# A change to a kernel

A Trainium2 kernel in raw Bass. Each change is traced through the code before it is run; then its result is given, and at the end why.

## The inputs

From the reference program:

~~~python
kernel_name = 'mk_adaln_d2_jaxref_r8_d7e0b1'
~~~

The reference program's inputs, by name, type and shape:

~~~text
L0_attn_x: float32 [1, 2048, 128]
L0_attn_W_q: float32 [128, 128]
L0_attn_W_dkv: float32 [128, 32]
L0_attn_W_uk: float32 [32, 128]
L0_attn_W_uv: float32 [32, 128]
L0_attn_W_o: float32 [128, 128]
L0_attn_ln_gamma: float32 [32]
L0_attn_ln_beta: float32 [32]
L0_ffn_Wr: float32 [8, 128]
L0_ffn_W1: float32 [8, 128, 512]
L0_ffn_W2: float32 [8, 512, 128]
L0_c: float32 [1, 128]
L0_wmod: float32 [128, 768]
L1_attn_Wq: float32 [16, 8, 8]
L1_attn_Wk: float32 [16, 8, 8]
L1_attn_Wv: float32 [16, 8, 8]
L1_attn_Wo: float32 [128, 128]
L1_ffn_gate_w: float32 [8, 128]
L1_ffn_expert_gate: float32 [8, 352, 128]
L1_ffn_expert_up: float32 [8, 352, 128]
L1_ffn_expert_down: float32 [8, 128, 352]
L1_ffn_shared_gate: float32 [352, 128]
L1_ffn_shared_up: float32 [352, 128]
L1_ffn_shared_down: float32 [128, 352]
L1_c: float32 [1, 128]
L1_wmod: float32 [128, 768]
~~~

## The kernel

This version passes the check below. Parts that the changes do not touch are left out, as marked.

~~~python
import numpy as np
import concourse.bass as bass
from concourse import mybir
from concourse.alu_op_type import AluOpType as ALU
from contextlib import ExitStack
F32 = mybir.dt.float32
BF = mybir.dt.bfloat16
U32 = mybir.dt.uint32
I32 = mybir.dt.int32
ACT = mybir.ActivationFunctionType
AX = mybir.AxisListType
P = 128
T = 2048
D = 128
H, HD = 16, 8
TILES = T // P
CH = 512
NC4 = T // CH
TPC = CH // P
# ... lines 20 to 25 stand in the diff
GH = 4
NG = H // GH
SHIFT0 = 96
MXBUF = 3
RTILES1 = 2 * T // P + E8 - 1
SLOTS = RTILES1 + 1
ROWS1 = SLOTS * P
F16 = mybir.dt.float16
C_ID, C_MN, C_MT, C_UP, C_BD, C_I8, C_IT, C_TH, C_IL, C_TK, C_TR, C_RS, C_IH, C_W = 0, 128, 256, 384, 512, 640, 648, 688, 704, 832, 864, 904, 1032, 1072
# ... lines 35 to 52 left out
def schedule():
# ... lines 54 to 71 left out
    while k < len(base) or s < NST or norms:
        b = len(rot) % MXBUF
        if norms and norms[0][0] <= pe or (k == len(base) and s == NST):
            _, kind, x = norms.pop(0)
# ... lines 76 to 133 left out
ORDER, ROT, _ = schedule()
# ... lines 135 to 137 left out
class Count:
    def __init__(self, sem):
        self.sem, self.value = sem, 0
# ... lines 141 to 143 left out
def open_first(nc, m, dram):
    with ExitStack() as ctx:
        sb = lambda n, s, d=F32: ctx.enter_context(nc.sbuf_tensor(n, s, d))
        free_q, free_k = (t[1][:].bitcast(F32).rearrange("p j t -> p (j t)") for t in (m.QS, m.KS))
        xn, hT = free_q[:, 0:T].rearrange("p (b d) -> p b d", d=D), free_q[:, T:2 * T]
# ... lines 149 to 156 left out
        ln = LayerNorm(nc, ctx, m, 0, xn)
        parts, bank = m.parts, m.bank
# ... lines 159 to 163 left out
        silu_done, bc_done, cols_ready, rows_ready, rows_out = (m.sem(n) for n in ("silu_done", "bc_done", "cols_ready", "rows_ready", "rows_out"))
        gates, modc_ready, weights_ready = Count(m.sem("gates_chain")), Count(m.sem("modc_ready")), m.sem("weights_ready")
# ... lines 166 to 181 left out
        with nc.Block() as block:
            @block.sync
            def _(sp):
# ... lines 185 to 211 left out
            def _(pe):
                def turn(c):
                    if c >= 2:
                        pe.wait_ge(ht_ready, c - 1)
                    ln.wait_chunk(pe, c)
                    for t4 in range(TPC):
                        mm = pe.transpose(bank[1 + c % 2][:, t4 * P:(t4 + 1) * P], xn[:, c * TPC + t4], m.consts[:, C_ID:C_ID + P])
                    mm.then_inc(turned, 1)
# ... lines 220 to 284 left out
            def _(act):
# ... lines 286 to 298 left out
                def split(n):
                    hi(n)
                    if n:
                        mid(n - 1)
# ... lines 303 to 322 left out
                for c in range(NC4):
                    act.wait_ge(latT_turned, c + 1)
                    act.activation(latT[:, cols(c)], bank[1 + c % 2][0:LAT], ACT.Identity, bias=m.lngb[:, 1:2],
                                   scale=m.lngb[:, 0:1]).then_inc(latT_ready, 1)
# ... lines 327 to 452 left out
class LayerNorm:
    def __init__(self, nc, ctx, m, n, xn):
        self.xn, self.taken = xn, 0
        self.roots = (0, NC4, NC4 + 1, 2 * NC4 + 1)[n]
        sb = lambda name, s: ctx.enter_context(nc.sbuf_tensor(f"{name}_ln{n}", s, F32))
        self.m, self.base = m, n * NC4
        self.st, self.mv = sb("st", [P, TILES, 6]), sb("mv", [P, TILES, 2])
        self.a, self.root, self.y, self.t, self.shift = (sb(k, [P, TILES]) for k in "a root y t shift".split())
        self.chain, self.var_ready, self.root_done, self.xn_ready = m.ln_chain, m.sem("ln_var"), m.sem("ln_root"), m.sem("ln_xn")
        self.shift_ready, self.shifts = m.sem("ln_shift"), n // 2 * NC4
# ... lines 463 to 495 left out
def open_second(nc, m, dram):
    with ExitStack() as ctx:
        sb = lambda name, s, d=F32: ctx.enter_context(nc.sbuf_tensor(f"{name}_pj1", s, d))
        hT, xn, got = sb("hT", [P, T]), sb("xn", [P, TILES, D]), sb("got", [P, TILES, 2, D])
        res = [sb(f"res{i}", [P, CH]) for i in range(2)]
        ln = LayerNorm(nc, ctx, m, 2, xn)
        parts, bank = m.parts, m.bank
# ... lines 503 to 505 left out
        turned, ht_ready, v_ready, v_out, proj_ready, hi_done, r_done, mid_done, lo_done = (m.sem("pj1_" + k) for k in names)
        product = lambda n: bank[4 + n % 4]
        cols = lambda c: slice(c * CH, (c + 1) * CH)
        with nc.Block() as block:
            @block.sync
            def _(sp):
                load_rows(sp, m, 0, dram, got)
                clear_shift(sp, m, dram, 0, m.sem("first_in0"))
                for c in range(2):
                    for i in range(2):
                        sp.wait_ge(lo_done, 2 * c + i + 1)
                        store(sp, m, 1, dram, i, cols(c), m.sem(f"stored{c}"))
                    if c == 0:
                        sp.wait_ge(m.sem("stored0"), 16 * 3)
                        load_q(sp, m, 1, dram, 0, cols(0), m.sem("first_in0"))
                        load_k(sp, m, 1, dram, 0, cols(0), m.sem("first_in0"))
                for i in range(2):
                    sp.wait_ge(lo_done, NS - 1 + i)
                    store(sp, m, 1, dram, i, slice(T // 2, T), m.sem("stored2"))
            @block.tensor
            def _(pe):
                def turn(c):
                    ln.wait_chunk(pe, c)
                    if c >= 2:
                        pe.wait_ge(ht_ready, c - 1)
                    for t4 in range(TPC):
                        mm = pe.transpose(bank[c % 2][:, t4 * P:(t4 + 1) * P], xn[:, c * TPC + t4], m.consts[:, C_ID:C_ID + P])
                    mm.then_inc(turned, 1)
# ... lines 534 to 615 left out
            def _(g):
                for n, (i, c) in enumerate(steps):
                    g.wait_ge(mid_done, n + 1)
                    g.tensor_tensor(parts[i][:, 2, cols(c)], res[n % 2][:], parts[i][:, 1, cols(c)], ALU.subtract).then_inc(lo_done, 1)
# ... lines 620 to 623 left out
def store(sp, m, L, dram, i, cols, done):
    dst = bass.AP(dram[f"{('q_parts', 'k_parts')[i]}{L}"].tensor, cols.start, [[T, P], [P * T, 3], [1, cols.stop - cols.start]])
    sp.dma_start(dst, m.parts[i][:, :, cols]).then_inc(done, 16)
# ... lines 627 to 673 left out
def attention(nc, m, L, dram, weight_loads, ln):
    with ExitStack() as ctx:
        sb = lambda name, s, d=F32: ctx.enter_context(nc.sbuf_tensor(f"{name}_at{L}", s, d))
# ... lines 677 to 704 left out
        with nc.Block() as block:
            @block.sync
            def _(sp):
# ... lines 708 to 726 left out
            def _(g):
# ... lines 728 to 752 left out
            def _(pe):
# ... lines 754 to 826 left out
                for item in ORDER:
# ... lines 828 to 831 left out
                    else:
                        _, s, half = item
# ... lines 834 to 838 left out
            def _(act):
# ... lines 840 to 844 left out
                for s, (g, Q, kb) in enumerate(STEPS):
                    off = step_off(s)
                    act.wait_ge(av_done, SB + s + 1)
                    for half in range(2):
                        act.wait_ge(st_ready[half], SB + s + 1)
                        act.activation(probs[:, s % 2, 2 * half:2 * half + 2, off:CH], st[half][:, :, off:CH], ACT.Exp,
                                       scale=SCALE).then_inc(exp_done[half], 1)
# ... lines 852 to 855 left out
            def _(v):
                if L == 0:
                    v.sem_inc(mx_free, MXBUF)
                for k, (kind, x) in enumerate(ROT):
# ... lines 860 to 879 left out
                    elif kind == "turn":
                        if x >= 4:
                            v.wait_ge(shift_set[x % 4], 16 * (L * (NU // 4) + x // 4))
                        v.tensor_copy(shrow[:, x % 4, :], buf[:].bitcast(BF)[0:2 * GH, 0:CH]).then_inc(shift_row, 1)
# ... lines 884 to 887 left out
                    elif kind == "out":
                        xs = m.x[:, x * TPC:(x + 1) * TPC].rearrange("p b d -> p (b d)")
                        v.tensor_tensor(xs, xs, buf[:], ALU.add).then_inc(mx_free, 1)
                        v.wait_ge(mx_free, RB + k + 1 + MXBUF)
                        ln.stats(v, x)
                    else:
                        g, Q = UNITS[x]
                        sums = buf[:].rearrange("p (q j c) -> p q j c", j=GH, c=32)
                        v.reciprocal(rec[:, x % 2], sums[:, :, :, HD]).then_inc(rec_ready, 1)
# ... lines 897 to 903 stand in the diff
        S3 = [P, TILES, E8]
        eq, cand, sel2 = (sb(k, S3) for k in "eq cand sel2".split())
        m1, m2, ix, sm, dif, ex = (sb(k, [P, TILES]) for k in "m1 m2 ix sm dif ex".split())
        both, run, based, rank = sb("both", [P, E8, TILES]), sb("run", [P, E8, TILES]), sb("based", [P, E8, TILES]), sb("rank", S3)
        shifted = sb("shifted", S3)
        ohs, ranked = sb("ohs", [P, 2, TILES, E8]), sb("ranked", [P, 2, TILES, E8])
        oh1, oh2 = ohs[:, 0], ohs[:, 1]
        slot, hi, lo = (sb(k, [P, 2 * TILES]) for k in "slot hi lo".split())
# ... lines 912 to 916 left out
        reach, zero8, ones = sb("reach", [P, 40]), sb("zero8", [P, P]), sb("ones", [P, P])
        xn = m.rows[:]
        ln.xn = xn
        lo_ready, hi_ready, found_ready = (m.sem("rt_" + n) for n in "lo hi found".split())
        grid = sb("grid", [P, 40, E8])
        turned, ht_ready, logits_ready, counted = (m.sem("rt_" + n) for n in "turned ht logits counted".split())
        both_ready, exp_in, exp_out, token_ready = (m.sem("rt_" + n) for n in "both exp_in exp_out token".split())
# ... lines 924 to 931 left out
        with nc.Block() as block:
            @block.sync
            def _(sp):
                for c in range(NC4):
                    ln.wait_chunk(sp, c)
                    sp.dma_start(dram[f"table{L}"].rearrange("(b p) d -> p b d", p=P)[:, c * TPC:(c + 1) * TPC],
                                 m.rows[:, c * TPC:(c + 1) * TPC]).then_inc(m.sem("rt_stored"), 16)
            @block.tensor
            def _(pe):
                def turn(c):
                    ln.wait_chunk(pe, c)
                    for t4 in range(TPC):
                        mm = pe.transpose(m.bank[c][:, t4 * P:(t4 + 1) * P], xn[:, c * TPC + t4], C[:, C_ID:C_ID + P])
                    mm.then_inc(turned, 1)
                turn(0)
                for c in range(NC4):
                    if c + 1 < NC4:
                        turn(c + 1)
                    pe.wait_ge(ht_ready, s4 + c + 1)
                    for b in range(c * TPC, (c + 1) * TPC):
                        mm = pe.matmul(m.bank[4][:, b * E8:(b + 1) * E8], hT[:, b * P:(b + 1) * P], m.wr[L], start=True, stop=True)
                mm.then_inc(logits_ready, 1)
                if shared:
                    shared.products(pe, 0, 2)
# ... lines 956 to 977 stand in the diff
                for c in range(NC4):
                    act.wait_ge(turned, s4 + c + 1)
                    act.activation(hT[:, c * CH:(c + 1) * CH], m.bank[c][:], ACT.Identity, bias=m.modc[:, 4 * L + 2:4 * L + 3],
                                   scale=m.modc[:, 4 * L + 3:4 * L + 4]).then_inc(ht_ready, 1)
                act.wait_ge(exp_in, L + 1)
                if L == 0:
                    act.activation(ex[:], dif[:], ACT.Exp).then_inc(exp_out, 1)
                else:
                    act.activation(f2(shifted[:]), f2(shifted[:]), ACT.Exp)
# ... lines 987 to 992 stand in the diff
                for c in range(NC4):
                    ln.normalise(v, c)
                v.memset(ones[:], 1.).then_inc(both_ready, 1)
                v.memset(zero8[:], 0.).then_inc(k.sem, 1)
                v.tensor_copy(m.iota[:], C[:, C_IL:C_IL + P]).then_inc(k.sem, 1)
                own = lambda n=1: v.wait_ge(k.sem, k.next(n))
                own(2)
                v.wait_ge(logits_ready, L + 1)
                for src, top, oh in ((val, m1, oh1), (sel2[:], m2, oh2)):
                    v.tensor_reduce(top[:], src, AX.X, ALU.max).then_inc(k.sem, 1)
# ... lines 1003 to 1005 left out
                    v.tensor_tensor(cand[:], eq[:], iota, ALU.mult).then_inc(k.sem, 1)
                    own()
                    v.tensor_reduce(ix[:], cand[:], AX.X, ALU.min).then_inc(k.sem, 1)
# ... lines 1009 to 1011 left out
                    if top is m1:
                        v.scalar_tensor_tensor(sel2[:], oh1, NEG, val, ALU.mult, ALU.add).then_inc(k.sem, 1)
# ... lines 1014 to 1024 left out
                if L == 1:
# ... lines 1026 to 1035 left out
                    v.scalar_tensor_tensor(based[:], base[:].unsqueeze(2).to_broadcast([P, E8, TILES]), float(P), run[:], ALU.mult, ALU.add).then_inc(k.sem, 1)
                    own()
                    total = based
                v.tensor_tensor(rank[:], total[:].rearrange("p e b -> p b e"), counts[:, 0:P].rearrange("p (e b) -> p b e", b=TILES), ALU.add).then_inc(k.sem, 1)
                own()
                v.tensor_tensor(ranked[:].rearrange("p i b e -> p i (b e)"), ohs[:].rearrange("p i b e -> p i (b e)"),
                                f2(rank[:]).unsqueeze(1).to_broadcast([P, 2, P]), ALU.mult).then_inc(k.sem, 1)
                own()
                v.tensor_reduce(slot[:], ranked[:].rearrange("p i b e -> p (i b) e"), AX.X, ALU.add).then_inc(k.sem, 1)
# ... lines 1045 to 1050 left out
                own()
                v.tensor_tensor(hi[:], slot[:], lo[:], ALU.subtract).then_inc(k.sem, 1)
                own()
                S32 = [P, 2 * TILES, SLOTS]
                v.tensor_tensor(is_hi[:], C[:, C_IH:C_IH + SLOTS].unsqueeze(1).to_broadcast(S32), hi[:].unsqueeze(2).to_broadcast(S32),
                                ALU.is_equal).then_inc(hi_ready, 1)
                for t in range(2 * TILES):
# ... lines 1058 to 1063 stand in the diff
                v.scalar_tensor_tensor(empty[:], found[0], 0., C[:, C_TR:C_TR + SLOTS], ALU.is_equal, ALU.mult).then_inc(k.sem, 1)
                own(2)
                v.scalar_tensor_tensor(row[:], found[0], 2., second[:], ALU.mult, ALU.add).then_inc(k.sem, 1)
                own()
                v.scalar_tensor_tensor(m.dest[:], row[:], -2., empty[:], ALU.add, ALU.add).then_inc(m.sem("rt_dest"), 1)
                v.wait_ge(exp_out, L + 1)
                if L == 0:
                    v.tensor_scalar(sm[:], ex[:], 1., None, ALU.add).then_inc(k.sem, 1)
                    own()
                else:
                    v.tensor_reduce(sm[:], shifted[:], AX.X, ALU.add).then_inc(k.sem, 1)
                    own()
                    v.tensor_scalar(sm[:], sm[:], 1e-20, 1., ALU.mult, ALU.add).then_inc(k.sem, 1)
                    own()
                    v.tensor_tensor(sm[:], sm[:], ex[:], ALU.add).then_inc(k.sem, 1)
                    own()
                    v.tensor_tensor(grid[:], C[:, C_IT:C_IT + 40].unsqueeze(2).to_broadcast([P, 40, E8]),
                                    texp[:].unsqueeze(1).to_broadcast([P, 40, E8]), ALU.is_ge).then_inc(k.sem, 1)
# ... lines 1082 to 1105 stand in the diff
    g.indirect_dma_start(out=dram[f"eo{L}"], out_offset=bass.IndirectOffsetOnAxis(ap=m.dest[:, n:n + 1], axis=0),
                         in_=rows, in_offset=None).then_inc(done, 16)
class SharedExpert:
    BANKS = (7, 6, 0, 2)
    def __init__(self, m, gw, uw, dw):
        self.m, self.gw, self.uw, self.dw = m, gw, uw, dw
        free = [q[:].bitcast(F32).rearrange("p j t -> p (j t)") for q in (m.QS[0], m.QS[1], m.KS[0])]
        place = lambda k: free[k // 8][:, k % 8 * CH:(k % 8 + 1) * CH]
        self.hid, self.up = [place(2 * n) for n in range(3 * NC4)], [place(2 * n + 1) for n in range(3 * NC4)]
        (self.gu_ready, self.act_out, self.hid_ready, self.down_ready, self.x_done, self.folded) = (
            m.sem("sh_" + n) for n in "gu act_out hid down x folded".split())
    def products(self, pe, first, last):
        m, S = self.m, E8
        for n in range(first, last):
            c, f = divmod(n, 3)
            o, w = BLOCKS1[f]
            if n >= 2:
                pe.wait_ge(self.act_out, 2 * (n - 1))
            for z, wt in enumerate((self.gw, self.uw)):
                mm = pe.matmul(m.bank[2 * (n % 2) + z][0:w], wt[:, S, o:o + w], m.hT[:, c * CH:(c + 1) * CH], start=True, stop=True)
            mm.then_inc(self.gu_ready, 1)
    def down(self, pe, c):
        m, S = self.m, E8
        pe.wait_ge(self.folded, 1)
        pe.wait_ge(self.hid_ready, 3 * c + 3)
        if c >= 2:
            pe.wait_ge(self.act_out, 2 * (9 + c))
        for t4 in range(TPC):
            for f, (o, w) in enumerate(BLOCKS1):
                mm = pe.matmul(m.bank[self.BANKS[c]][:, t4 * P:(t4 + 1) * P], self.hid[3 * c + f][0:w, t4 * P:(t4 + 1) * P],
                               self.dw[0:w, S, f], start=f == 0, stop=f == 2)
        mm.then_inc(self.down_ready, 1)
    def on_act(self, act):
        for n in range(3 * NC4):
            w = BLOCKS1[n % 3][1]
            act.wait_ge(self.gu_ready, n + 1)
            act.activation(self.hid[n][0:w], self.m.bank[2 * (n % 2)][0:w], ACT.Silu).then_inc(self.act_out, 1)
            act.copy(self.up[n][0:w], self.m.bank[2 * (n % 2) + 1][0:w]).then_inc(self.act_out, 1)
# ... lines 1144 to 1357 stand in the diff
        added, written = m.sem("cb_added"), m.sem("cb_written")
        with nc.Block() as block:
            @block.vector
            def _(v):
                for c in range(NC4):
                    add_rows(v, m, 1, c, got)
            @block.scalar
            def _(act):
                for c in range(NC4):
                    scale_rows(act, m, 1, c, got)
            @block.sync
            def _(sp):
                load_rows(sp, m, 1, dram, got)
                for c in range(NC4):
                    sp.wait_ge(added, (TPC + 1) * (NC4 + c + 1))
                    sp.dma_start(out[0].rearrange("(b p) d -> p b d", p=P)[:, c * TPC:(c + 1) * TPC], m.x[:, c * TPC:(c + 1) * TPC]).then_inc(written, 16)
                sp.wait_ge(written, 16 * NC4)
class Memory:
    def __init__(self, nc, ctx):
        sb = lambda n, s, d=F32: ctx.enter_context(nc.sbuf_tensor(n, s, d))
        self.sems = {}
        self.new_sem = lambda n: ctx.enter_context(nc.semaphore(n))
        self.x, self.vall = sb("x", [P, TILES, D]), sb("vall", [P, TILES, D])
# ... lines 1381 to 1390 left out
        self.consts, self.wq, self.wdkv = at["consts"], at["wq0"], at["wdkv"]
# ... lines 1392 to 1396 left out
        self.modc, self.gates = sb("modc", [P, 8]), sb("gates", [P, 4, D])
        self.iota = sb("iota", [P, P], F16)
        self.token, self.dest, self.share = sb("token", [P, SLOTS], U32), sb("dest", [P, SLOTS], U32), sb("share", [P, 2, TILES])
        self.tile_expert = sb("tile_expert", [P, 40], I32)
        self.st = [ctx.enter_context(nc.psum_tensor(f"st{i}", [P, 2, CH], F32)) for i in range(2)]
        self.mxb = [ctx.enter_context(nc.psum_tensor(f"mx{i}", [P, CH], F32)) for i in range(MXBUF)]
        self.avb = ctx.enter_context(nc.psum_tensor("av", [P, CH], F32))
        self.bank = [self.st[0][:, 0], self.st[0][:, 1], self.st[1][:, 0], self.st[1][:, 1]] + [b[:] for b in self.mxb] + [self.avb[:]]
        self.ln_chain, self.pj_chain, self.rt_chain = (Count(self.sem(n)) for n in ("ln_chain", "pj_chain", "rt_chain"))
        self.weights_total = 0
    def sem(self, name):
        if name not in self.sems:
            self.sems[name] = self.new_sem(name)
        return self.sems[name]
def adaln_two_layers(nc, *aps):
    dram = dict(zip(INPUTS, aps))
    out = aps[-1]
    for L in range(2):
# ... lines 1415 to 1417 left out
        dram[f"eo{L}"] = nc.dram_tensor(f"eo{L}", [2 * T + (0, ROWS1)[L], D], F32).ap()
    with ExitStack() as ctx:
        m = Memory(nc, ctx)
        open_first(nc, m, dram)
        for L in range(2):
            if L:
                open_second(nc, m, dram)
            with ExitStack() as wctx:
                if L == 0:
                    w1 = m.weights[:, 0:E8 * FF0].rearrange("p (e f) -> p e f", f=FF0)
                    w2 = m.weights[:, E8 * FF0:2 * E8 * FF0].rearrange("p (k d) -> p k d", d=D)
                    weight_loads = [(w1[:, e], dram["w1"][e]) for e in range(E8)] + [
                        (w2[:, 4 * e:4 * e + 4], dram["w2"][e].rearrange("(k p) d -> p k d", p=P)) for e in range(E8)]
                else:
                    n1 = (E8 + 1) * FF1
                    gw, uw = (m.weights[:, i * n1:(i + 1) * n1].rearrange("p (e f) -> p e f", f=FF1) for i in range(2))
                    dw = m.weights[:, 2 * n1:2 * n1 + (E8 + 1) * 3 * D].rearrange("p (e k d) -> p e k d", k=3, d=D)
                    weight_loads = [(dst[:, 3 * z:3 * z + 3], dram[key][:, 3 * z:3 * z + 3])
                                    for z in range(3) for dst, key in ((gw, "gw"), (uw, "uw"), (dw, "dw"))]
                m.weights_total += len(weight_loads)
                ln = LayerNorm(nc, wctx, m, 2 * L + 1, None)
# ... lines 1439 to 1451 stand in the diff
    a = {k: np.asarray(v) for k, v in i.items()}
    q = np.arange(P)
    consts = np.zeros((P, C_W), np.float32)
    consts[:, C_ID:C_ID + P] = np.eye(P)
    consts[:, C_MN:C_MN + P] = np.where(q[None, :] <= q[:, None], 0, NEG)
    consts[:, C_MT:C_MT + P] = np.where(q[:, None] <= q[None, :], 0, NEG)
    consts[:, C_UP:C_UP + P] = np.where(q[:, None] < q[None, :], 0, -1)
    consts[:, C_RS:C_RS + P] = q[None, :] % TILES > 0
# ... lines 1460 to 1465 left out
    consts[:, C_TK:C_TK + 2 * TILES] = np.tile(P * np.arange(TILES), 2)[None, :] + q[:, None] + 1
# ... lines 1467 to 1473 left out
    dw = np.zeros((E8 + 1, 3 * P, D), np.float32)
    dw[:E8, :FF1] = a["L1_ffn_expert_down"].transpose(0, 2, 1)
    dw[E8, :FF1] = a["L1_ffn_shared_down"].T
    both = lambda e, s: np.concatenate([a[e], a[s][None]]).transpose(2, 0, 1)
# ... lines 1478 to 1490 left out
def kernel(**inputs):
# ... lines 1492 to 1496 left out
    for name in INPUTS:
        a = np.ascontiguousarray(laid[name])
        arrays[f"in_{name}_dram"] = a
        args.append(nc.dram_tensor(f"in_{name}_dram", a.shape, mybir.dt.from_np(a.dtype), kind="ExternalInput").ap())
    args.append(nc.dram_tensor("out_0_dram", (1, T, D), F32, kind="ExternalOutput").ap())
# ... lines 1502 to 1504 left out
~~~

## The check

Each version is built for the chip and then run in the instruction-level simulator with its race detector on. The run must end, and the outputs must be finite and agree with the reference within bounds. A version can fail by a data race, a semaphore race, a deadlock, NaN or inf, wrong values, a read of memory that it has not written, or a refusal by the build. The simulator fills memory that was never written with NaN and refuses most reads of bytes that still belong to an earlier tile.

## Change 1, to the kernel above

~~~diff
--- before.py
+++ after.py
@@ -20,6 +20,8 @@
 LAT = 32
 E8 = 8
 FF0, FF1 = 512, 352
+FB0, FB1 = FF0 // P, 3
+TAKEN1 = 12
 EPS = 1e-5
 NEG = -1e30
 SCALE = float(1 / np.sqrt(np.float32(HD)))
@@ -897,7 +899,7 @@
                         v.wait_ge(rec_ready, UB + x + 1)
                         v.tensor_tensor(att[:, TPC * Q:TPC * Q + TPC, GH * g:GH * g + GH], sums[:, :, :, 0:HD],
                                         rec[:, x % 2].unsqueeze(3).to_broadcast([P, TPC, GH, HD]), ALU.mult).then_inc(mx_free, 1)
-def route(nc, m, L, dram, ln, shared=None):
+def route(nc, m, L, dram, ln, experts, shared=None):
     with ExitStack() as ctx:
         sb = lambda name, s, d=F32: ctx.enter_context(nc.sbuf_tensor(f"{name}_rt{L}", s, d))
         hT = m.hT
@@ -956,22 +958,27 @@
                 pe.wait_ge(both_ready, 2 * L + 2)
                 pe.matmul(counts[:, 0:P], C[:, C_UP:C_UP + P], f2(both[:]), start=True, stop=True)
                 pe.matmul(counts[:, P:2 * P], ones[:], f2(both[:]), start=True, stop=True).then_inc(counted, 1)
-                if shared:
-                    shared.products(pe, 2, 7)
-                pe.wait_ge(hi_ready, L + 1)
-                for t8 in range(4):
-                    if shared:
-                        shared.products(pe, 7 + t8, 8 + t8)
+                def inverse(t8):
                     pe.wait_ge(lo_ready, L * 4 + t8 + 1)
                     for t in range(8 * t8, 8 * t8 + 8):
                         mm = pe.matmul(found[0], told[:, t], is_hi[:, t], start=t == 0, stop=t == 2 * TILES - 1, skip_group_check=True)
                         if t >= TILES:
                             mm = pe.matmul(found[1], told[:, t], is_hi[:, t], start=t == TILES, stop=t == 2 * TILES - 1, skip_group_check=True)
-                mm.then_inc(found_ready, 1)
+                    return mm
                 if shared:
-                    shared.products(pe, 11, 12)
+                    shared.products(pe, 2, 6)
+                pe.wait_ge(hi_ready, L + 1)
+                inverse(0)
+                if shared:
+                    shared.products(pe, 6, 7)
+                inverse(1)
+                inverse(2)
+                inverse(3).then_inc(found_ready, 1)
+                if shared:
+                    shared.products(pe, 7, 12)
                     for c in range(NC4):
                         shared.down(pe, c)
+                experts.on_tensor(pe)
             @block.scalar
             def _(act):
                 ln.take_root(act)
@@ -987,6 +994,7 @@
                     act.activation(ex[:], dif[:], ACT.Exp).then_inc(exp_out, 1)
                 if shared:
                     shared.on_act(act)
+                experts.on_act(act)
             @block.vector
             def _(v):
                 ln.invert(v)
@@ -1058,6 +1066,8 @@
                     ins = v.tensor_scalar(told[:, t], m.iota[:], lo[:, t:t + 1], C[:, C_TK + t:C_TK + t + 1], ALU.is_equal, ALU.mult)
                     if t % 8 == 7:
                         ins.then_inc(lo_ready, 1)
+                if shared:
+                    shared.hidden(v, 0, 6)
                 v.wait_ge(found_ready, L + 1)
                 v.tensor_scalar(m.token[:], found[0], -1., 0., ALU.add, ALU.max).then_inc(token_ready, 1)
                 v.tensor_scalar(second[:], found[1], 0., None, ALU.is_gt).then_inc(k.sem, 1)
@@ -1082,24 +1092,24 @@
                     own()
                     v.tensor_reduce(reach[:], grid[:], AX.X, ALU.add).then_inc(k.sem, 1)
                     own()
-                    v.tensor_scalar(m.tile_expert[:], reach[:], float(E8 - 1), None, ALU.min).then_inc(k.sem, 1)
-                    own()
+                    v.tensor_scalar(m.tile_expert[:], reach[:], float(E8 - 1), None, ALU.min).then_inc(m.sem("rt_experts"), 1)
                 v.reciprocal(m.share[:, 0], sm[:]).then_inc(k.sem, 1)
                 own()
                 v.tensor_tensor(m.share[:, 1], ex[:], m.share[:, 0], ALU.mult).then_inc(k.sem, 1)
                 own()
                 if shared:
-                    shared.on_vector(v)
+                    shared.hidden(v, 6, 3 * NC4)
+                    shared.add(v)
+                experts.on_vector(v)
             @block.gpsimd
             def _(g):
                 if shared:
                     shared.on_pool(g)
                 g.wait_ge(m.sem("rt_stored"), 16 * NC4 * (L + 1))
                 g.wait_ge(token_ready, L + 1)
-                for n in range(TPC):
-                    take(g, m, L, dram, n)
+                experts.on_pool(g)
 def take(g, m, L, dram, n):
-    e, t4 = (n % 4, 0) if L else (n // TPC % 4, n % TPC)
+    e, t4 = (n % TAKEN1, 0) if L else (n // TPC % 4, n % TPC)
     g.indirect_dma_start(out=m.got[e][:, t4], out_offset=None, in_=dram[f"table{L}"],
                          in_offset=bass.IndirectOffsetOnAxis(ap=m.token[:, n:n + 1], axis=0)).then_inc(m.sem(f"f{L}_taken{e}"), 16)
 def put(g, m, L, dram, n, rows, done):
@@ -1144,214 +1154,198 @@
     def on_pool(self, g):
         down = self.dw[:, E8]
         g.tensor_tensor(down, down, self.m.gates[:, 3:4, :].to_broadcast([P, 3, D]), ALU.mult).then_inc(self.folded, 1)
-    def on_vector(self, v):
-        for n in range(3 * NC4):
+    def hidden(self, v, first, last):
+        for n in range(first, last):
             w = BLOCKS1[n % 3][1]
             v.wait_ge(self.act_out, 2 * n + 2)
             v.tensor_tensor(self.hid[n][0:w], self.hid[n][0:w], self.up[n][0:w], ALU.mult).then_inc(self.hid_ready, 1)
+    def add(self, v):
         for c in range(NC4):
             v.wait_ge(self.down_ready, c + 1)
             xs = self.m.x[:, c * TPC:(c + 1) * TPC].rearrange("p b d -> p (b d)")
             v.tensor_tensor(xs, xs, self.m.bank[self.BANKS[c]], ALU.add).then_inc(self.x_done, 1)
             v.wait_ge(self.x_done, c + 1)
-def experts0(nc, m, dram, w1, w2):
-    with ExitStack() as ctx:
-        sb = lambda name, s, d=F32: ctx.enter_context(nc.sbuf_tensor(f"{name}_f0", s, d))
-        rows = m.got
-        hT = [sb(f"hTf{i}", [P, CH]) for i in range(2)]
-        hid = [sb(f"hid{i}", [P, TPC, CH]) for i in range(2)]
-        eo = [sb(f"eo{i}", [P, TPC, D]) for i in range(4)]
-        taken, stored = [m.sem(f"f0_taken{i}") for i in range(4)], [m.sem(f"f0_stored{i}") for i in range(4)]
-        turned, ht_ready, up_ready, hid_ready, down_ready, eo_ready = (m.sem("f0_" + n) for n in "turned ht up hid down eo".split())
-        FB = FF0 // P
-        bank = m.bank
-        with nc.Block() as block:
-            @block.gpsimd
-            def _(g):
-                def take_expert(e):
-                    if e >= 4:
-                        g.wait_ge(turned, e - 3)
-                    for t4 in range(TPC):
-                        take(g, m, 0, dram, e * TPC + t4)
-                for e in range(1, 4):
-                    take_expert(e)
-                g.wait_ge(m.sem("rt_dest"), 1)
-                for e in range(E8):
-                    for t4 in range(TPC):
-                        g.wait_ge(eo_ready, e * TPC + t4 + 1)
-                        put(g, m, 0, dram, e * TPC + t4, eo[e % 4][:, t4], stored[e % 4])
-                    if e + 4 < E8:
-                        take_expert(e + 4)
-                for i in range(4):
-                    g.wait_ge(stored[i], 16 * TPC * E8 // 4)
-            @block.tensor
-            def _(pe):
-                def turn(e):
-                    pe.wait_ge(taken[e % 4], 16 * TPC * (e // 4 + 1))
-                    for t4 in range(TPC):
-                        mm = pe.transpose(bank[e % 2][:, t4 * P:(t4 + 1) * P], rows[e % 4][:, t4], m.consts[:, C_ID:C_ID + P])
-                    mm.then_inc(turned, 1)
-                turn(0)
-                for e in range(E8):
-                    pe.wait_ge(ht_ready, e + 1)
-                    for f in range(FB):
-                        if e:
-                            pe.wait_ge(hid_ready, (e - 1) * FB + f + 1)
-                        pe.matmul(bank[2 + f][:], w1[:, e, f * P:(f + 1) * P], hT[e % 2][:], start=True, stop=True).then_inc(up_ready, 1)
-                    if e + 1 < E8:
-                        turn(e + 1)
-                    if e >= 2:
-                        pe.wait_ge(eo_ready, (e - 1) * TPC)
-                    for t4 in range(TPC):
-                        for f in range(FB):
-                            if t4 == 0:
-                                pe.wait_ge(hid_ready, e * FB + f + 1)
-                            mm = pe.matmul(bank[6 + e % 2][:, t4 * P:(t4 + 1) * P], hid[e % 2][:, f, t4 * P:(t4 + 1) * P], w2[:, e * FB + f],
-                                           start=f == 0, stop=f == FB - 1)
-                    mm.then_inc(down_ready, 1)
-            @block.scalar
-            def _(act):
-                def modulate(e):
-                    act.wait_ge(turned, e + 1)
-                    act.activation(hT[e % 2][:], bank[e % 2][:], ACT.Identity, bias=m.modc[:, 2:3], scale=m.modc[:, 3:4]).then_inc(ht_ready, 1)
-                modulate(0)
-                for e in range(E8):
-                    for f in range(FB):
-                        if e >= 2 and f == 0:
-                            act.wait_ge(down_ready, e - 1)
-                        act.wait_ge(up_ready, e * FB + f + 1)
-                        act.activation(hid[e % 2][:, f], bank[2 + f][:], ACT.Gelu).then_inc(hid_ready, 1)
-                    if e + 1 < E8:
-                        modulate(e + 1)
-            @block.vector
-            def _(v):
-                for e in range(E8):
-                    if e >= 4:
-                        v.wait_ge(stored[e % 4], 16 * TPC * (e // 4))
-                    v.wait_ge(down_ready, e + 1)
-                    for t4 in range(TPC):
-                        v.tensor_tensor(eo[e % 4][:, t4], bank[6 + e % 2][:, t4 * P:(t4 + 1) * P], m.gates[:, 1], ALU.mult).then_inc(eo_ready, 1)
+class Experts0:
+    def __init__(self, nc, ctx, m, dram, w1, w2):
+        sb = lambda n, s, d=F32: ctx.enter_context(nc.sbuf_tensor(f"{n}_f0", s, d))
+        self.m, self.dram, self.w1, self.w2, self.rows = m, dram, w1, w2, m.got
+        self.hT = [m.vall[:, 4 * i:4 * i + 4].rearrange("p b d -> p (b d)") for i in range(2)]
+        self.hid = [sb(f"hid{i}", [P, TPC, CH]) for i in range(2)]
+        self.eo = [m.hT[:, i * CH:(i + 1) * CH].rearrange("p (b d) -> p b d", d=D) for i in range(4)]
+        self.taken, self.stored = [m.sem(f"f0_taken{i}") for i in range(4)], [m.sem(f"f0_stored{i}") for i in range(4)]
+        (self.turned, self.ht_ready, self.up_ready, self.hid_ready, self.down_ready, self.eo_ready) = (
+            m.sem("f0_" + n) for n in "turned ht up hid down eo".split())
+    def on_pool(self, g):
+        def take_expert(e):
+            if e >= 4:
+                g.wait_ge(self.turned, e - 3)
+            for t4 in range(TPC):
+                take(g, self.m, 0, self.dram, e * TPC + t4)
+        for e in range(4):
+            take_expert(e)
+        g.wait_ge(self.m.sem("rt_dest"), 1)
+        for e in range(E8):
+            for t4 in range(TPC):
+                g.wait_ge(self.eo_ready, e * TPC + t4 + 1)
+                put(g, self.m, 0, self.dram, e * TPC + t4, self.eo[e % 4][:, t4], self.stored[e % 4])
+            if e + 4 < E8:
+                take_expert(e + 4)
+        for i in range(4):
+            g.wait_ge(self.stored[i], 16 * TPC * E8 // 4)
+    def on_tensor(self, pe):
+        m, bank, rows, hT, hid = self.m, self.m.bank, self.rows, self.hT, self.hid
+        def turn(e):
+            pe.wait_ge(self.taken[e % 4], 16 * TPC * (e // 4 + 1))
+            for t4 in range(TPC):
+                mm = pe.transpose(bank[e % 2][:, t4 * P:(t4 + 1) * P], rows[e % 4][:, t4], m.consts[:, C_ID:C_ID + P])
+            mm.then_inc(self.turned, 1)
+        turn(0)
+        for e in range(E8):
+            pe.wait_ge(self.ht_ready, e + 1)
+            for f in range(FB0):
+                if e:
+                    pe.wait_ge(self.hid_ready, (e - 1) * FB0 + f + 1)
+                pe.matmul(bank[2 + f][:], self.w1[:, e, f * P:(f + 1) * P], hT[e % 2][:], start=True, stop=True).then_inc(self.up_ready, 1)
+            if e + 1 < E8:
+                turn(e + 1)
+            if e >= 2:
+                pe.wait_ge(self.eo_ready, (e - 1) * TPC)
+            elif e == 0:
+                pe.wait_ge(m.sem("rt_dest"), 1)
+            for t4 in range(TPC):
+                for f in range(FB0):
+                    if t4 == 0:
+                        pe.wait_ge(self.hid_ready, e * FB0 + f + 1)
+                    mm = pe.matmul(bank[6 + e % 2][:, t4 * P:(t4 + 1) * P], hid[e % 2][:, f, t4 * P:(t4 + 1) * P], self.w2[:, e * FB0 + f],
+                                   start=f == 0, stop=f == FB0 - 1)
+            mm.then_inc(self.down_ready, 1)
+    def on_act(self, act):
+        m, bank, hT, hid = self.m, self.m.bank, self.hT, self.hid
+        def modulate(e):
+            act.wait_ge(self.turned, e + 1)
+            act.activation(hT[e % 2][:], bank[e % 2][:], ACT.Identity, bias=m.modc[:, 2:3], scale=m.modc[:, 3:4]).then_inc(self.ht_ready, 1)
+        modulate(0)
+        for e in range(E8):
+            for f in range(FB0):
+                if e >= 2 and f == 0:
+                    act.wait_ge(self.down_ready, e - 1)
+                act.wait_ge(self.up_ready, e * FB0 + f + 1)
+                act.activation(hid[e % 2][:, f], bank[2 + f][:], ACT.Gelu).then_inc(self.hid_ready, 1)
+            if e + 1 < E8:
+                modulate(e + 1)
+    def on_vector(self, v):
+        for e in range(E8):
+            if e >= 4:
+                v.wait_ge(self.stored[e % 4], 16 * TPC * (e // 4))
+            v.wait_ge(self.down_ready, e + 1)
+            for t4 in range(TPC):
+                v.tensor_tensor(self.eo[e % 4][:, t4], self.m.bank[6 + e % 2][:, t4 * P:(t4 + 1) * P], self.m.gates[:, 1],
+                                ALU.mult).then_inc(self.eo_ready, 1)
 BLOCKS1 = [(0, P), (P, P), (2 * P, FF1 - 2 * P)]
-def experts1(nc, m, dram, gw, uw, dw):
-    with ExitStack() as ctx:
-        sb = lambda name, s, d=F32: ctx.enter_context(nc.sbuf_tensor(f"{name}_f1", s, d))
-        rows = [r[:, 0] for r in m.got]
-        hT = [sb(f"hTt{i}", [P, P]) for i in range(2)]
-        sg = [sb(f"sg{i}", [P, FF1]) for i in range(2)]
-        hid = [sb(f"hid{i}", [P, FF1]) for i in range(2)]
-        hidT = [sb(f"hidT{i}", [P, 3, P]) for i in range(2)]
-        eo = [sb(f"eo{i}", [P, D]) for i in range(4)]
-        taken, stored = [m.sem(f"f1_taken{i}") for i in range(4)], [m.sem(f"f1_stored{i}") for i in range(4)]
-        (turned, ht_ready, gu_ready, silu_done, hid_ready, hid_turned, hidT_ready, down_ready, eo_ready) = (
+class Experts1:
+    def __init__(self, nc, ctx, m, dram, gw, uw, dw):
+        sb = lambda n, s, d=F32: ctx.enter_context(nc.sbuf_tensor(f"{n}_f1", s, d))
+        self.m, self.dram, self.gw, self.uw, self.dw, self.rows = m, dram, gw, uw, dw, [r[:, 0] for r in m.got]
+        self.hT, self.sg, self.hid = ([sb(f"{k}{i}", [P, w]) for i in range(2)] for k, w in (("hTt", P), ("sg", FF1), ("hidt", FF1)))
+        self.hidT = [sb(f"hidT{i}", [P, FB1, P]) for i in range(2)]
+        self.eo = [sb(f"eo{i}", [P, D]) for i in range(4)]
+        self.taken, self.stored = [m.sem(f"f1_taken{i}") for i in range(TAKEN1)], [m.sem(f"f1_stored{i}") for i in range(4)]
+        (self.turned, self.ht_ready, self.gu_ready, self.silu_done, self.hid_ready, self.hid_turned, self.hidT_ready, self.down_ready, self.eo_ready) = (
             m.sem("f1_" + n) for n in "turned ht gu silu hid hid_turned hidT down eo".split())
-        G, U, X, O = m.bank[0:2], m.bank[2:4], m.bank[4:6], m.bank[6:8]
-        N, ident = RTILES1, m.consts[:, C_ID:C_ID + P]
-        Q4 = ROWS1 // P // 4
-        with nc.Block() as block:
-            @block.gpsimd
-            def _(g):
-                g.wait_ge(m.sem("rt_dest"), 2)
-                for n in range(4, N + 7):
-                    if n < N:
-                        g.wait_ge(turned, n - 3)
-                        take(g, m, 1, dram, n)
-                    if n >= 7:
-                        g.wait_ge(eo_ready, n - 6)
-                        put(g, m, 1, dram, n - 7, eo[(n - 7) % 4][:], stored[(n - 7) % 4])
-                for z in range(4):
-                    g.wait_ge(stored[z], 16 * len(range(z, N, 4)))
-            @block.tensor
-            def _(pe):
-                expert = lambda n: pe.value_load(m.tile_expert[0:1, bass.ds(n, 1)], min_val=0, max_val=E8 - 1)
-                def turn(z, q):
-                    pe.wait_ge(taken[z], 16 * (q + 1))
-                    pe.transpose(X[z % 2][:, 0:P], rows[z], ident).then_inc(turned, 1)
-                def gate_up(n, z):
-                    e = expert(n)
-                    pe.wait_ge(ht_ready, n + 1)
-                    pe.matmul(G[z % 2][:, 0:FF1], hT[z % 2][:], gw[:, bass.ds(e, 1), :], start=True, stop=True)
-                    pe.matmul(U[z % 2][:, 0:FF1], hT[z % 2][:], uw[:, bass.ds(e, 1), :], start=True, stop=True).then_inc(gu_ready, 1)
-                def turn_hidden(n, z, later=True):
-                    if later:
-                        pe.wait_ge(ht_ready, n + 3)
-                    pe.wait_ge(hid_ready, n + 1)
-                    for f, (o, w) in enumerate(BLOCKS1):
-                        mm = pe.transpose(X[z % 2][0:w, (f + 1) * P:(f + 2) * P], hid[z % 2][:, o:o + w], ident)
-                    mm.then_inc(hid_turned, 1)
-                def down(n, z, reused=True):
-                    e = expert(n)
-                    if reused:
-                        pe.wait_ge(eo_ready, n - 1)
-                    pe.wait_ge(hidT_ready, n + 1)
-                    for f, (o, w) in enumerate(BLOCKS1):
-                        mm = pe.matmul(O[z % 2][:, 0:P], hidT[z % 2][0:w, f], dw[0:w, bass.ds(e, 1), f], start=f == 0, stop=f == 2)
-                    mm.then_inc(down_ready, 1)
-                turn(0, 0)
-                turn(1, 0)
-                gate_up(0, 0)
-                for n in range(1, 5):
-                    turn((n + 1) % 4, (n + 1) // 4)
-                    gate_up(n, n % 4)
-                    turn_hidden(n - 1, (n - 1) % 4)
-                    if n >= 2:
-                        down(n - 2, (n - 2) % 4, n >= 4)
-                with pe.Fori(1, Q4 - 1) as i:
-                    for z in range(1, 5):
-                        turn((z + 1) % 4, i + (z + 1) // 4)
-                        gate_up(4 * i + z, z % 4)
-                        turn_hidden(4 * i + z - 1, (z - 1) % 4)
-                        down(4 * i + z - 2, (z - 2) % 4)
-                for n in range(4 * Q4 - 3, N):
-                    if n + 1 < N:
-                        turn((n + 1) % 4, (n + 1) // 4)
-                    gate_up(n, n % 4)
-                    turn_hidden(n - 1, (n - 1) % 4, n + 1 < N)
-                    down(n - 2, (n - 2) % 4)
-                turn_hidden(N - 1, (N - 1) % 4, False)
-                down(N - 2, (N - 2) % 4)
-                down(N - 1, (N - 1) % 4)
-            @block.scalar
-            def _(act):
-                def modulate(n, z):
-                    act.wait_ge(turned, n + 1)
-                    act.activation(hT[z % 2][:], X[z % 2][:, 0:P], ACT.Identity, bias=m.modc[:, 6:7], scale=m.modc[:, 7:8]).then_inc(ht_ready, 1)
-                def silu(n, z, reused=True):
-                    if reused:
-                        act.wait_ge(hid_ready, n - 1)
-                    act.wait_ge(gu_ready, n + 1)
-                    act.activation(sg[z % 2][:], G[z % 2][:, 0:FF1], ACT.Silu).then_inc(silu_done, 1)
-                modulate(0, 0)
-                for n in range(4):
-                    modulate(n + 1, n + 1)
-                    silu(n, n, n >= 2)
-                with act.Fori(1, Q4 - 1) as i:
-                    for z in range(4):
-                        modulate(4 * i + z + 1, z + 1)
-                        silu(4 * i + z, z)
-                for n in range(4 * Q4 - 4, N):
-                    if n + 1 < N:
-                        modulate(n + 1, n + 1)
-                    silu(n, n)
-            @block.vector
-            def _(v):
-                def hidden(n):
-                    v.wait_ge(silu_done, n + 1)
-                    v.tensor_tensor(hid[n % 2][:], U[n % 2][:, 0:FF1], sg[n % 2][:], ALU.mult).then_inc(hid_ready, 1)
-                def hidden_turned(n):
-                    v.wait_ge(hid_turned, n + 1)
-                    v.tensor_copy(hidT[n % 2][:], X[n % 2][:, P:4 * P].rearrange("p (f t) -> p f t", t=P)).then_inc(hidT_ready, 1)
-                def finish(n):
-                    if n >= 4:
-                        v.wait_ge(stored[n % 4], 16 * (n // 4))
-                    v.wait_ge(down_ready, n + 1)
-                    v.tensor_tensor(eo[n % 4][:], O[n % 2][:, 0:P], m.gates[:, 3], ALU.mult).then_inc(eo_ready, 1)
-                for n in range(N + 2):
-                    if n < N:
-                        hidden(n)
-                    if 1 <= n <= N:
-                        hidden_turned(n - 1)
-                    if n >= 2:
-                        finish(n - 2)
+        self.G, self.U, self.X, self.O = m.bank[0:2], m.bank[2:4], m.bank[4:6], m.bank[6:8]
+    def on_pool(self, g):
+        def store(n):
+            g.wait_ge(self.eo_ready, n + 1)
+            put(g, self.m, 1, self.dram, n, self.eo[n % 4][:], self.stored[n % 4])
+        for n in range(TAKEN1):
+            take(g, self.m, 1, self.dram, n)
+        g.wait_ge(self.m.sem("rt_dest"), 2)
+        for n in range(RTILES1):
+            if n + TAKEN1 < RTILES1:
+                g.wait_ge(self.turned, n + 1)
+                take(g, self.m, 1, self.dram, n + TAKEN1)
+            store(n)
+        for z in range(4):
+            g.wait_ge(self.stored[z], 16 * len(range(z, RTILES1, 4)))
+    def on_tensor(self, pe):
+        m, ident = self.m, self.m.consts[:, C_ID:C_ID + P]
+        def turn(n):
+            pe.wait_ge(self.taken[n % TAKEN1], 16 * (n // TAKEN1 + 1))
+            if n >= 2:
+                pe.wait_ge(self.ht_ready, n - 1)
+            pe.transpose(self.X[n % 2][:, 0:P], self.rows[n % TAKEN1], ident).then_inc(self.turned, 1)
+        def gate_up(n, e):
+            if n < 2:
+                pe.wait_ge(m.sem("sh_x"), NC4)
+            else:
+                pe.wait_ge(self.hid_ready, n - 1)
+            pe.wait_ge(self.ht_ready, n + 1)
+            for bank, wt in ((self.G, self.gw), (self.U, self.uw)):
+                mm = pe.matmul(bank[n % 2][:, 0:FF1], self.hT[n % 2][:], wt[:, bass.ds(e, 1), 0:FF1], start=True, stop=True)
+            mm.then_inc(self.gu_ready, 1)
+        def turn_hidden(n):
+            if n >= 2:
+                pe.wait_ge(self.hidT_ready, n - 1)
+            if n + 2 < RTILES1:
+                pe.wait_ge(self.ht_ready, n + 3)
+            pe.wait_ge(self.hid_ready, n + 1)
+            for f, (o, w) in enumerate(BLOCKS1):
+                mm = pe.transpose(self.X[n % 2][0:w, (f + 1) * P:(f + 2) * P], self.hid[n % 2][:, o:o + w], ident)
+            mm.then_inc(self.hid_turned, 1)
+        def down(n, e):
+            if n >= 2:
+                pe.wait_ge(self.eo_ready, n - 1)
+            pe.wait_ge(self.hidT_ready, n + 1)
+            for f, (o, w) in enumerate(BLOCKS1):
+                mm = pe.matmul(self.O[n % 2][:, 0:P], self.hidT[n % 2][0:w, f], self.dw[0:w, bass.ds(e, 1), f], start=f == 0, stop=f == FB1 - 1)
+            mm.then_inc(self.down_ready, 1)
+        turn(0)
+        pe.wait_ge(m.sem("rt_experts"), 1)
+        expert = []
+        for n in range(RTILES1 + 2):
+            if n + 1 < RTILES1:
+                turn(n + 1)
+            if n < RTILES1:
+                expert.append(pe.value_load(m.tile_expert[0:1, n:n + 1], min_val=0, max_val=E8 - 1))
+                gate_up(n, expert[n])
+            if 1 <= n <= RTILES1:
+                turn_hidden(n - 1)
+            if n >= 2:
+                down(n - 2, expert[n - 2])
+    def on_act(self, act):
+        m = self.m
+        def modulate(n):
+            act.wait_ge(self.turned, n + 1)
+            if n >= 2:
+                act.wait_ge(self.gu_ready, n - 1)
+            act.activation(self.hT[n % 2][:], self.X[n % 2][:, 0:P], ACT.Identity, bias=m.modc[:, 6:7], scale=m.modc[:, 7:8]).then_inc(self.ht_ready, 1)
+        modulate(0)
+        for n in range(RTILES1):
+            if n + 1 < RTILES1:
+                modulate(n + 1)
+            if n >= 2:
+                act.wait_ge(self.hid_ready, n - 1)
+            act.wait_ge(self.gu_ready, n + 1)
+            act.activation(self.sg[n % 2][:], self.G[n % 2][:, 0:FF1], ACT.Silu).then_inc(self.silu_done, 1)
+    def on_vector(self, v):
+        for n in range(RTILES1 + 2):
+            if n < RTILES1:
+                if n >= 2:
+                    v.wait_ge(self.hid_turned, n - 1)
+                v.wait_ge(self.silu_done, n + 1)
+                v.tensor_tensor(self.hid[n % 2][:], self.U[n % 2][:, 0:FF1], self.sg[n % 2][:], ALU.mult).then_inc(self.hid_ready, 1)
+            if 1 <= n <= RTILES1:
+                k = n - 1
+                if k >= 2:
+                    v.wait_ge(self.down_ready, k - 1)
+                v.wait_ge(self.hid_turned, k + 1)
+                v.tensor_copy(self.hidT[k % 2][:], self.X[k % 2][:, P:4 * P].rearrange("p (f t) -> p f t", t=P)).then_inc(self.hidT_ready, 1)
+            if n >= 2:
+                k = n - 2
+                if k >= 4:
+                    v.wait_ge(self.stored[k % 4], 16 * (k // 4))
+                v.wait_ge(self.down_ready, k + 1)
+                v.tensor_tensor(self.eo[k % 4][:], self.O[k % 2][:, 0:P], self.m.gates[:, 3], ALU.mult).then_inc(self.eo_ready, 1)
 def combine(nc, m, dram, out):
     with ExitStack() as ctx:
         got = ctx.enter_context(nc.sbuf_tensor("got_cb", [P, TILES, 2, D], F32))
@@ -1439,13 +1433,11 @@
                 attention(nc, m, L, dram, weight_loads, ln)
                 m.hT = wctx.enter_context(nc.sbuf_tensor(f"hT{L}", [P, T], F32))
                 m.rows = wctx.enter_context(nc.sbuf_tensor(f"rows{L}", [P, TILES, D], F32))
-                m.got = [wctx.enter_context(nc.sbuf_tensor(f"taken{L}_{z}", [P, TPC, D], F32)) for z in range(4)]
+                m.got = [wctx.enter_context(nc.sbuf_tensor(f"taken{L}_{z}", [P, (TPC, 1)[L], D], F32)) for z in range((4, TAKEN1)[L])]
                 if L == 0:
-                    route(nc, m, L, dram, ln)
-                    experts0(nc, m, dram, w1, w2)
+                    route(nc, m, L, dram, ln, Experts0(nc, wctx, m, dram, w1, w2))
                 else:
-                    route(nc, m, L, dram, ln, SharedExpert(m, gw, uw, dw))
-                    experts1(nc, m, dram, gw, uw, dw)
+                    route(nc, m, L, dram, ln, Experts1(nc, wctx, m, dram, gw, uw, dw), SharedExpert(m, gw, uw, dw))
         combine(nc, m, dram, out)
 INPUTS = ["x", "mod", "pack", "lpack", "cos", "sin", "zo", "zrow", "w1", "w2", "gw", "uw", "dw"]
 def layout(i):
~~~

### Trace

1. Diff in order.
   - New constants FB0 = 4, FB1 = 3, TAKEN1 = 12.
   - `route` takes `experts`.
   - PE in `route`: products are regrouped to 2..5, 6 and 7..11 around `inverse(0..3)`. Then come `shared.down` and `experts.on_tensor`.
   - ACT: `experts.on_act` is appended.
   - Vector: `shared.hidden(v, 0, 6)` goes before the `found_ready` wait. `tile_expert` now increments `rt_experts`. `hidden(6, 12)`, `add` and `experts.on_vector` follow the shares.
   - Pool: `experts.on_pool`. `take` uses `n % TAKEN1`.
   - `Experts0` and `Experts1` are classes inside route's block, so the block boundary between routing and experts is gone.
   - `got` becomes 12 tiles of [P,1,D] for L = 1. Experts0's `hT` lies on `m.vall` and its `eo` on `m.hT`.

2. Does the new order on PE and Vector deadlock at L = 1? PE issues products 0..5 before `hi_ready`. Product 5 waits `act_out >= 8`, and ACT supplies that without Vector once `exp_in` is met. Vector's `hidden` n = 5 waits `act_out >= 12`, which needs `gu_ready` 6, already issued by PE. Vector sets `hi_ready` and all four `lo_ready` before `hidden(0, 6)`. `inverse(1)` follows product 6, which waits `act_out >= 10`. There is no cycle.

3. Removed waits at L = 0, banks 0 to 3. `turn(0)` writes bank 0 after PE has waited for all four route `ht_ready`, so ACT has read banks 0..3. Bank 4 held the logits: Vector read them before the `lo_ready` increments that PE waited for. `counts` was read into `rank` before `hi_ready` too. Both close.

4. Where does `found` lie? Its definition is among lines 924 to 931, left out. The printed code narrows it. `found[0]` accumulates t = 0..31 and `found[1]` starts at t = 16, in the middle of that group. The Trainium skill, on PSUM, says a `first_mm` clears the written bits of the whole 2 KiB bank over the quadrants written, so with one bank `found[0]` would lose its sum. The passing code therefore keeps them in two banks. At L = 1 the old code ran products 7..10 into banks 0..3 between the accumulating matmuls, so both banks are among 4..7.

5. Does L = 0 protect them? The new line `elif e == 0: pe.wait_ge(m.sem("rt_dest"), 1)` stands directly before the first write of bank 6. `rt_dest` comes after `m.token`, `second`, `empty` and `row`, all the reads of `found`. If `found` is in 6 and 7, this closes L = 0: bank 7 is first written at e = 1, later on the same queue. Banks 4 and 5 are written earlier, by `bank[2 + f]` with f = 2, 3, after only f0 `ht_ready >= 1`. If either half of `found` were in 4 or 5 (the same at both layers), those writes would be unordered with Vector's reads, since ACT's modulate depends only on `turned` and its Exp.

6. L = 1 with `found` in banks 6 and 7. PE: `inverse(3).then_inc(found_ready, 1)`, products 7..11, then `down(0)` into `BANKS[0]` = 7 and `down(1)` into `BANKS[1]` = 6. Waits of `down(0)`: `folded >= 1` (Pool, early), `hid_ready >= 3`, and no `act_out` for c < 2. `down(1)` waits `hid_ready >= 6`.

7. Which Vector instruction makes `hid_ready` 3 and 6? Before, `on_vector` ran after the shares, so `hid_ready` 3 came after every read of `found`. Now `hidden(v, 0, 6)` brings `hid_ready` to 6 before `v.wait_ge(found_ready, L + 1)`. The reads `tensor_scalar(m.token[:], found[0]...)`, `second` from `found[1]`, and `empty` and `row` from `found[0]` all come later. So both waits in step 6 can be met with none of the reads done.

8. Does another edge hold PE back? Products 7..11 wait `act_out` 12..20, which is ACT's work. ACT's waits are `gu_ready` and the earlier `exp_in`; neither follows Vector's reads of `found`. `rt_experts` is waited for only in `on_tensor`, after all the downs. `rt_dest >= 2` is waited for only by Pool. `folded` is Pool's multiply. `down(2)` needs `hid_ready >= 9`, which does follow the reads, but it comes after both writes. Nothing orders `down(0)` and `down(1)` with the reads. Five products of time in between are no semaphore edge.

9. Experts1 hand-overs. `turn(n)` waits `ht_ready >= n-1`, so X[n%2] columns 0:P are free. `gate_up` for n < 2 waits `sh_x >= 4`, so banks 0, 2, 6 and 7 have been added. For n = 2 it waits `hid_ready >= 1`, freeing G and U. `down(n)` waits `eo_ready >= n-1`. Last trip n = 40: `down(38)` waits `eo_ready` 37. The Pool take of slot n+12 waits `turned >= n+1`. ACT's hT reuse waits `gu_ready >= n-1`. These hold.

10. Experts0 overlays. `eo` on `m.hT` is written after `down_ready`, later on PE's queue than the logits matmuls that read hT, and matmuls complete in order. `m.vall` was last used as `told`, which the `inverse` matmuls read, earlier on PE's queue than `turn(0)`. Space: at L = 1 `got` shrinks from 8192 to 6144 bytes; a full sum cannot be formed.

11. Weighing: PE's shared down products overwrite PSUM banks that Vector may still be reading for `found`, by step 5's placement. The alternative placement in 4 or 5, if common to both layers, gives a race at L = 0 instead. The exact banks are in a left-out line, but both layouts lead to an unordered write and read. A less certain risk is the 39 unrolled `value_load` registers. The forecast is a data race.

Verdict before the run: it fails with a data race (chance of passing: 12 in 100).

### Result

The version failed with a data race.

~~~text
PsumBankConflict: PSUM bank conflict (core 0): PE WRITE(av) and the earlier DVE READ(av) both use PSUM bank 7, partitions 0-31, and nothing orders them: the earlier instruction is DVE instruction #2497 and engine PE is only synchronized with DVE instructions through #2490.
Prior Instruction I-26755 : DVE TensorScalarPtr wait:S[rt_chain]>=58 out=[dt.float32@row_rt1_set:[[40, 128], [1, 40]]] in=[dt.float32@av_set:[[512, 128], [1, 40]], 2, dt.float32@second_rt1_set:[[40, 128], [1, 40]]] op0=AluOpType.mult reverse0=False op1=AluOpType.add reverse1=False apply_transpose=False is_tensor_scalar_addr=False is_scalar_tensor_tensor=True is_tensor_tensor_scan=False negate_second_output=False  update:S[rt_chain]++1
Current Instruction I-23986 :  PE Matmult wait:S[sh_hid]>=3 out=[dt.float32@av_set:[[512, 128], [1, 128]]] in=[dt.float32@weights_set+9408:[[9792, 128], [1, 128]], dt.float32@qs0_set:[[4096, 128], [1, 128]]] start_tensor_calc=True stop_tensor_calc=False tile_size=(128, 128) tile_position=(0, 0) 
~~~

## Trying a fix

Steps 6 to 8 found this: PE's `down(0)` waits `S[sh_hid]>=3`, which ends its view at DVE #2490. `hidden` n = 3, 4, 5, `token`, `second` and `empty` then lead to #2497, the `row` read of bank 7. PE needs `rt_dest` at 2 before the downs, covering bank 6 too.

~~~diff
--- before.py
+++ after.py
@@ -977,4 +977,5 @@
                 if shared:
                     shared.products(pe, 7, 12)
+                    pe.wait_ge(m.sem("rt_dest"), L + 1)
                     for c in range(NC4):
                         shared.down(pe, c)
~~~

`m.dest` is computed after all four reads of `found` and raises `rt_dest` to 2, so `down(0)` and `down(1)` follow them. No cycle arises: Vector needs `found_ready` and `act_out` 12, both supplied by work that PE issues earlier, and the later `hidden` calls need only products 0 to 11. No space is added. The remaining risk is a second fault in the unrolled `Experts1`, whose hand-overs appear closed when recounted. Chance of passing: 84 in 100.

The patched version passed the check.

The run confirms that the downs no longer race with Vector's reads of `found`, and that no second fault in the unrolled `Experts1` stops the check; the patched version was not run on a chip. The wait cures the fault. It gives up the overlap of the shared downs with those reads and with the write of `m.dest`, and keeps `hidden(v, 0, 6)` early. The head of `SharedExpert.down`, at `c == 0`, would serve equally.

## Why change 1 failed

The deciding rule is that accesses by two engines to one PSUM bank and quadrant must be ordered. It is in the message and on the Trainium skill's PSUM page, which says an overlap raises `PSUM_COLLISION`, with wrong data for the reader; an earlier write would replace the sums.

In the passing kernel `shared.on_vector(v)` ran after `m.share`, so every count of `hid_ready` came after the reads of `found`. On a chip the result can be wrong when the timing falls that way; this version was not run on one.

The trace in hindsight. The forecast of a data race was right. Step 7 decided it, with step 8 excluding another edge.

One overstatement: step 5 says that writes to bank 4 or 5 "would be unordered with Vector's reads". The read into `m.token` is ordered: `token_ready`, Pool's takes, `taken`, `turned`, `ht_ready`. Only `second`, `empty` and `row` would be unordered.

Step 4 misplaces one product. The old loop issued product 7 before the first matmul into `found[0]`, so only products 8..10 ran between the accumulating matmuls. They write banks 0 to 3 as well, so the step's conclusion stands.

Steps 4 and 5 inferred the place of `found` from left-out lines. The message settles `found[0]` in bank 7. `found[1]` in bank 6 is likely; the patched version leaves the L = 0 code alone and passes, which speaks against bank 4 or 5. Step 10's last use of `m.vall` also rested on lines not printed. The `value_load` risk in step 11 is also in the patched version, so the check does not object to it.

To carry over. When work is moved ahead of a read on one engine, list each semaphore count it raises and each consumer of that count. A consumer that overwrites what the read takes, here by reusing a PSUM bank, may have relied on the old position to come after the read.
